# Later drain slots for the phase A output chain in the ACT, DVE and PE streams where phase A overlaps phase B

A Trainium2 kernel in raw Bass, reviewed for correctness before it was run.

## The reference

~~~python
import numpy as np
import jax
import jax.numpy as jnp
def _softmax(x, axis=-1):
    return jax.nn.softmax(x, axis=axis)
def _gelu(x):
    return jax.nn.gelu(x, approximate=True)
def _silu(x):
    return jax.nn.silu(x)
def _sigmoid(x):
    return jax.nn.sigmoid(x)
def _layernorm(x, axis=-1, eps=1e-05):
    m = jnp.mean(x, axis=axis, keepdims=True)
    v = jnp.var(x, axis=axis, keepdims=True)
    return (x - m) / jnp.sqrt(v + eps)
def _scatter_add(tgt, idx, src, axis=0):
    return tgt.at[idx].add(src)
def _segment_sum(src, seg, n):
    return jax.ops.segment_sum(src, seg, n)
kernel_name = 'mk_xattn_ffn_d2_seqx_r8_90decf'
def setup_inputs(seed: int=0):
    np.random.seed(seed)
    _w = jnp.asarray
    def _rec_inputs():
        import jax
        import jax.numpy as jnp
        _rk = jax.random.key(seed)
        x = 7.22e-05 + 1 * jax.random.normal(jax.random.fold_in(_rk, 1), (8, 128, 128), jnp.float32)
        _lenS = 128 - jax.random.randint(jax.random.fold_in(_rk, 7), (8,), 0, max(1, 128 // 4) + 1, jnp.int32)
        _lenS2 = 77 - jax.random.randint(jax.random.fold_in(_rk, 8), (8,), 0, max(1, 77 // 4) + 1, jnp.int32)
        _ctx_1024P = jax.random.normal(jax.random.fold_in(_rk, 11), (8, 16, 128), jnp.float32)
        _ctx_1024c = jax.random.dirichlet(jax.random.fold_in(_rk, 511), 0.3 * jnp.ones((16,), jnp.float32), (8, 77))
        _ctx_1024t = jnp.einsum('bsk,bkd->bsd', _ctx_1024c, _ctx_1024P)
        _ctx_1024t = _ctx_1024t * jax.lax.rsqrt(jnp.mean(jnp.square(_ctx_1024t)) + 1e-12) * 0.953939
        ctx_1024 = 4.13588e-05 + 0.999923 * (_ctx_1024t + 0.3 * jax.random.normal(jax.random.fold_in(_rk, 611), (8, 77, 128), jnp.float32))
        _validS = jnp.arange(128)[None, :] < _lenS[:, None]
        _validS2 = jnp.arange(77)[None, :] < _lenS2[:, None]
        _causal = jnp.tril(jnp.ones((128, 128), dtype=bool))
        mask_Bx1xSxS2_bk1 = jnp.broadcast_to(_validS2[:, None, None, :], (8, 1, 128, 77))
        return (x, ctx_1024, mask_Bx1xSxS2_bk1)
    x, ctx_1024, mask_Bx1xSxS2_bk1 = _rec_inputs()
    def _L0_xattn_setup():
        import jax, jax.numpy as jnp
        import numpy as np
        B, S, D, H = (4, 256, 128, 16)
        HD = D // H
        key = jax.random.key(seed)
        ks = jax.random.split(key, 12)
        scale = 1.0 / np.sqrt(D)
        inp = {'queries': jax.random.normal(ks[0], (B, S, D), jnp.float32), 'keys': jax.random.normal(ks[1], (B, S, D), jnp.float32), 'values': jax.random.normal(ks[2], (B, S, D), jnp.float32), 'mask': jax.random.randint(ks[3], (B, 1, S, S), 0, 2).astype(bool), 'Wq': jax.random.normal(ks[4], (D, D), jnp.float32) * scale, 'bq': jnp.zeros((D,), jnp.float32), 'Wk': jax.random.normal(ks[5], (D, D), jnp.float32) * scale, 'bk': jnp.zeros((D,), jnp.float32), 'Wv': jax.random.normal(ks[6], (D, D), jnp.float32) * scale, 'bv': jnp.zeros((D,), jnp.float32), 'Wo': jax.random.normal(ks[7], (D, D), jnp.float32) * scale, 'bo': jnp.zeros((D,), jnp.float32)}
        return inp
    _L0_xattn_all = _L0_xattn_setup()
    _L0_xattn_in = {k: v for k, v in _L0_xattn_all.items() if k in ('Wq', 'bq', 'Wk', 'bk', 'Wv', 'bv', 'Wo', 'bo')}
    del _L0_xattn_all
    def _L0_ffn_setup():
        import jax, jax.numpy as jnp
        import numpy as np
        TOP_K = 2
        EPS = 1e-09
        key = jax.random.key(seed)
        ks = jax.random.split(key, 6)
        B, T, D, H, E = (4, 256, 128, 256, 8)
        x = jax.random.normal(ks[0], (B, T, D), dtype=jnp.float32)
        Wg = jax.random.normal(ks[1], (E, D), dtype=jnp.float32) * 0.02
        W1 = jax.random.normal(ks[2], (E, 2 * H, D), dtype=jnp.float32) * 0.02
        b1 = jax.random.normal(ks[3], (E, 2 * H), dtype=jnp.float32) * 0.02
        Wo = jax.random.normal(ks[4], (D, H), dtype=jnp.float32) * 0.02
        bo = jax.random.normal(ks[5], (D,), dtype=jnp.float32) * 0.02
        return {'x': x, 'Wg': Wg, 'W1': W1, 'b1': b1, 'Wo': Wo, 'bo': bo}
    _L0_ffn_all = _L0_ffn_setup()
    _L0_ffn_in = {k: v for k, v in _L0_ffn_all.items() if k in ('Wg', 'W1', 'b1', 'Wo', 'bo')}
    del _L0_ffn_all
    def _L1_xattn_setup():
        import jax, jax.numpy as jnp
        import numpy as np
        DIM = 128
        NUM_HEADS = 16
        DIM_HEAD = 64
        INNER = NUM_HEADS * DIM_HEAD
        SCALE = DIM_HEAD ** (-0.5)
        def _layernorm(x, gamma, beta, eps=1e-05):
            mu = jnp.mean(x, axis=-1, keepdims=True)
            var = jnp.mean(jnp.square(x - mu), axis=-1, keepdims=True)
            return (x - mu) * jax.lax.rsqrt(var + eps) * gamma + beta
        key = jax.random.key(seed)
        ks = jax.random.split(key, 8)
        B, SQ, SK = (2, 256, 512)
        x = jax.random.normal(ks[0], (B, SQ, DIM), dtype=jnp.float32)
        context = jax.random.normal(ks[1], (B, SK, DIM), dtype=jnp.float32)
        ln_gamma = jnp.ones((DIM,), jnp.float32)
        ln_beta = jnp.zeros((DIM,), jnp.float32)
        w_q = jax.random.normal(ks[2], (DIM, INNER), dtype=jnp.float32) / np.sqrt(DIM)
        w_kv = jax.random.normal(ks[3], (DIM, 2 * INNER), dtype=jnp.float32) / np.sqrt(DIM)
        w_out = jax.random.normal(ks[4], (INNER, DIM), dtype=jnp.float32) / np.sqrt(INNER)
        b_out = jnp.zeros((DIM,), jnp.float32)
        gate = jnp.array([0.5], jnp.float32)
        return {'x': x, 'context': context, 'ln_gamma': ln_gamma, 'ln_beta': ln_beta, 'w_q': w_q, 'w_kv': w_kv, 'w_out': w_out, 'b_out': b_out, 'gate': gate}
    _L1_xattn_all = _L1_xattn_setup()
    _L1_xattn_in = {k: v for k, v in _L1_xattn_all.items() if k in ('ln_gamma', 'ln_beta', 'w_q', 'w_kv', 'w_out', 'b_out', 'gate')}
    del _L1_xattn_all
    def _L1_ffn_setup():
        import jax, jax.numpy as jnp
        import numpy as np
        B, S, H = (2, 256, 128)
        E, K, F_EXP, F_SHARED = (16, 2, 64, 128)
        key = jax.random.key(seed)
        ks = jax.random.split(key, 9)
        sc = 1.0 / np.sqrt(H)
        scf = 1.0 / np.sqrt(F_EXP)
        scfs = 1.0 / np.sqrt(F_SHARED)
        return {'x': jax.random.normal(ks[0], (B, S, H), dtype=jnp.float32), 'router_w': jax.random.normal(ks[1], (H, E), dtype=jnp.float32) * sc, 'gate_w': jax.random.normal(ks[2], (E, H, F_EXP), dtype=jnp.float32) * sc, 'up_w': jax.random.normal(ks[3], (E, H, F_EXP), dtype=jnp.float32) * sc, 'down_w': jax.random.normal(ks[4], (E, F_EXP, H), dtype=jnp.float32) * scf, 'shared_gate_w': jax.random.normal(ks[5], (H, F_SHARED), dtype=jnp.float32) * sc, 'shared_up_w': jax.random.normal(ks[6], (H, F_SHARED), dtype=jnp.float32) * sc, 'shared_down_w': jax.random.normal(ks[7], (F_SHARED, H), dtype=jnp.float32) * scfs}
    _L1_ffn_all = _L1_ffn_setup()
    _L1_ffn_in = {k: v for k, v in _L1_ffn_all.items() if k in ('router_w', 'gate_w', 'up_w', 'down_w', 'shared_gate_w', 'shared_up_w', 'shared_down_w')}
    del _L1_ffn_all
    return {'x': x, 'ctx_1024': ctx_1024, 'mask_Bx1xSxS2_bk1': mask_Bx1xSxS2_bk1, 'L0_xattn_Wq': _L0_xattn_in['Wq'], 'L0_xattn_bq': _L0_xattn_in['bq'], 'L0_xattn_Wk': _L0_xattn_in['Wk'], 'L0_xattn_bk': _L0_xattn_in['bk'], 'L0_xattn_Wv': _L0_xattn_in['Wv'], 'L0_xattn_bv': _L0_xattn_in['bv'], 'L0_xattn_Wo': _L0_xattn_in['Wo'], 'L0_xattn_bo': _L0_xattn_in['bo'], 'L0_ffn_Wg': _L0_ffn_in['Wg'], 'L0_ffn_W1': _L0_ffn_in['W1'], 'L0_ffn_b1': _L0_ffn_in['b1'], 'L0_ffn_Wo': _L0_ffn_in['Wo'], 'L0_ffn_bo': _L0_ffn_in['bo'], 'L1_xattn_ln_gamma': _L1_xattn_in['ln_gamma'], 'L1_xattn_ln_beta': _L1_xattn_in['ln_beta'], 'L1_xattn_w_q': _L1_xattn_in['w_q'], 'L1_xattn_w_kv': _L1_xattn_in['w_kv'], 'L1_xattn_w_out': _L1_xattn_in['w_out'], 'L1_xattn_b_out': _L1_xattn_in['b_out'], 'L1_xattn_gate': _L1_xattn_in['gate'], 'L1_ffn_router_w': _L1_ffn_in['router_w'], 'L1_ffn_gate_w': _L1_ffn_in['gate_w'], 'L1_ffn_up_w': _L1_ffn_in['up_w'], 'L1_ffn_down_w': _L1_ffn_in['down_w'], 'L1_ffn_shared_gate_w': _L1_ffn_in['shared_gate_w'], 'L1_ffn_shared_up_w': _L1_ffn_in['shared_up_w'], 'L1_ffn_shared_down_w': _L1_ffn_in['shared_down_w']}
def reference(x, ctx_1024, mask_Bx1xSxS2_bk1, L0_xattn_Wq, L0_xattn_bq, L0_xattn_Wk, L0_xattn_bk, L0_xattn_Wv, L0_xattn_bv, L0_xattn_Wo, L0_xattn_bo, L0_ffn_Wg, L0_ffn_W1, L0_ffn_b1, L0_ffn_Wo, L0_ffn_bo, L1_xattn_ln_gamma, L1_xattn_ln_beta, L1_xattn_w_q, L1_xattn_w_kv, L1_xattn_w_out, L1_xattn_b_out, L1_xattn_gate, L1_ffn_router_w, L1_ffn_gate_w, L1_ffn_up_w, L1_ffn_down_w, L1_ffn_shared_gate_w, L1_ffn_shared_up_w, L1_ffn_shared_down_w):
    import jax
    import jax.numpy as jnp
    def _L0_xattn_ref(queries, keys, values, mask, Wq, bq, Wk, bk, Wv, bv, Wo, bo):
        import jax, jax.numpy as jnp
        import numpy as np
        B, S, D, H = (4, 256, 128, 16)
        HD = D // H
        b, sq, d = queries.shape
        def split_heads(x):
            return x.reshape(b, x.shape[1], H, HD).transpose(0, 2, 1, 3)
        q = split_heads(queries @ Wq + bq)
        k = split_heads(keys @ Wk + bk)
        v = split_heads(values @ Wv + bv)
        scores = jnp.einsum('bhqd,bhkd->bhqk', q, k) / jnp.sqrt(jnp.float32(HD))
        scores = jnp.where(mask, jnp.float32(-1000000000000000.0), scores)
        attn = jax.nn.softmax(scores, axis=-1)
        ctx = jnp.einsum('bhqk,bhkd->bhqd', attn, v)
        ctx = ctx.transpose(0, 2, 1, 3).reshape(b, sq, d)
        return ctx @ Wo + bo
    def _L0_ffn_ref(x, Wg, W1, b1, Wo, bo):
        import jax, jax.numpy as jnp
        import numpy as np
        TOP_K = 2
        EPS = 1e-09
        E = Wg.shape[0]
        gate_logits = jnp.einsum('btd,ed->bte', x, Wg)
        gate_scores = jax.nn.softmax(gate_logits, axis=-1)
        topk_val, topk_idx = jax.lax.top_k(gate_scores, TOP_K)
        topk_val = topk_val / (topk_val.sum(axis=-1, keepdims=True) + EPS)
        comb = (jax.nn.one_hot(topk_idx, E, dtype=x.dtype) * topk_val[..., None]).sum(axis=-2)
        out = jnp.zeros_like(x)
        for e in range(E):
            h = jnp.einsum('btd,hd->bth', x, W1[e]) + b1[e]
            a, b = jnp.split(h, 2, axis=-1)
            g = a * jax.nn.sigmoid(b)
            eo = jnp.einsum('bth,dh->btd', g, Wo) + bo
            out = out + eo * comb[..., e:e + 1]
        return out
    def _L1_xattn_ref(x, context, ln_gamma, ln_beta, w_q, w_kv, w_out, b_out, gate):
        import jax, jax.numpy as jnp
        import numpy as np
        DIM = 128
        NUM_HEADS = 16
        DIM_HEAD = 64
        INNER = NUM_HEADS * DIM_HEAD
        SCALE = DIM_HEAD ** (-0.5)
        def _layernorm(x, gamma, beta, eps=1e-05):
            mu = jnp.mean(x, axis=-1, keepdims=True)
            var = jnp.mean(jnp.square(x - mu), axis=-1, keepdims=True)
            return (x - mu) * jax.lax.rsqrt(var + eps) * gamma + beta
        B, SQ, _ = x.shape
        SK = context.shape[1]
        xn = _layernorm(x, ln_gamma, ln_beta)
        q = (xn @ w_q).reshape(B, SQ, NUM_HEADS, DIM_HEAD)
        kv = context @ w_kv
        k, v = jnp.split(kv, 2, axis=-1)
        k = k.reshape(B, SK, NUM_HEADS, DIM_HEAD)
        v = v.reshape(B, SK, NUM_HEADS, DIM_HEAD)
        scores = jnp.einsum('bqhd,bkhd->bhqk', q * SCALE, k)
        attn = jax.nn.softmax(scores, axis=-1)
        out = jnp.einsum('bhqk,bkhd->bqhd', attn, v).reshape(B, SQ, INNER)
        out = out @ w_out + b_out
        return out * jnp.tanh(gate[0])
    def _L1_ffn_ref(x, router_w, gate_w, up_w, down_w, shared_gate_w, shared_up_w, shared_down_w):
        import jax, jax.numpy as jnp
        import numpy as np
        B, S, H = (2, 256, 128)
        E, K, F_EXP, F_SHARED = (16, 2, 64, 128)
        b, s, h = x.shape
        T = b * s
        x_flat = x.reshape(T, h)
        shared_out = jax.nn.silu(x @ shared_gate_w) * (x @ shared_up_w) @ shared_down_w
        router_probs = jax.nn.softmax(x_flat @ router_w, axis=-1)
        topk_probs, topk_idx = jax.lax.top_k(router_probs, K)
        coeff = jnp.einsum('tk,tke->te', topk_probs, jax.nn.one_hot(topk_idx, E, dtype=x.dtype))
        def expert_step(acc, ws):
            g, u, d, c = ws
            inter = jax.nn.silu(x_flat @ g) * (x_flat @ u)
            return (acc + inter @ d * c[:, None], None)
        routed, _ = jax.lax.scan(expert_step, jnp.zeros((T, h), dtype=x.dtype), (gate_w, up_w, down_w, coeff.T))
        return routed.reshape(b, s, h) + shared_out
    x = x + _L0_xattn_ref(_layernorm(x, axis=-1), ctx_1024, ctx_1024, mask_Bx1xSxS2_bk1, L0_xattn_Wq, L0_xattn_bq, L0_xattn_Wk, L0_xattn_bk, L0_xattn_Wv, L0_xattn_bv, L0_xattn_Wo, L0_xattn_bo)
    x = x + _L0_ffn_ref(_layernorm(x, axis=-1), L0_ffn_Wg, L0_ffn_W1, L0_ffn_b1, L0_ffn_Wo, L0_ffn_bo)
    x = x + _L1_xattn_ref(_layernorm(x, axis=-1), ctx_1024, L1_xattn_ln_gamma, L1_xattn_ln_beta, L1_xattn_w_q, L1_xattn_w_kv, L1_xattn_w_out, L1_xattn_b_out, L1_xattn_gate)
    x = x + _L1_ffn_ref(_layernorm(x, axis=-1), L1_ffn_router_w, L1_ffn_gate_w, L1_ffn_up_w, L1_ffn_down_w, L1_ffn_shared_gate_w, L1_ffn_shared_up_w, L1_ffn_shared_down_w)
    return x
_drawn_inputs = setup_inputs
def setup_inputs(seed=0):
    import zlib
    import numpy as np
    out = dict(_drawn_inputs(seed))
    spreads = {'L0_xattn_bq': (0.0, 0.1),
     'L0_xattn_bk': (0.0, 2.0),
     'L0_xattn_bv': (0.0, 0.1),
     'L0_xattn_bo': (0.0, 0.1),
     'L1_xattn_ln_gamma': (1.0, 0.6),
     'L1_xattn_ln_beta': (0.0, 0.55),
     'L1_xattn_b_out': (0.0, 0.1)}
    factors = {'L0_ffn_b1': 21.721}
    for name, (base, spread) in spreads.items():
        noise = np.random.default_rng([zlib.crc32(name.encode()), seed]).standard_normal(out[name].shape)
        drawn = base * np.exp(spread * noise) if base else spread * noise
        out[name] = jnp.asarray(drawn.astype(out[name].dtype))
    for name, factor in factors.items():
        out[name] = (out[name] * factor).astype(out[name].dtype)
    return out
~~~

## The kernel before

This version passed the check below.

Parts that the change does not touch are left out, as marked.

~~~python
from contextlib import ExitStack
import concourse.bass as bass
from concourse import mybir
B, S, D, K, H = 8, 128, 128, 77, 16
HK = H * K
KC = (HK + 127) // 128
KLAST = HK - 128 * (KC - 1)
HD = D // H
KEYS = 128 // H
OW = HD + 1
NK = B * K
NKH = NK // 2
E0, F0 = 8, 256
EP = 4
E1, F1, FS = 16, 64, 128
EI = E1 * F1
IC = (EI + FS) // 128
HEADS = [(0, 5), (5, 10), (10, 16)]
CHUNKS = [(0, 4), (4, 8), (8, 10)]
PT_BANKS_A, PT_BANKS = (3, 4, 3), (3, 4, 7)
START_A, START_B, START_C, START_D = 0, B + .5, 2 * B + 1, 3 * B + 2.5
ICHUNKS = [(0, 4), (4, 8), (8, 9)]
WIDE = 2 * EI + 2 * FS + E1
WPIECE = WIDE // B
EPS, EPS_TOP = 1e-5, 1e-9
MASKED = -1e15
BIG = 3.0e38
RC = (NK + 127) // 128
# ... lines 29 to 38 left out
def rows_of(c):
    return 128 if c < KC - 1 else KLAST
class Tile:
    def __init__(self, n, odd):
# ... lines 43 to 73 left out
def beside(tail, head):
    a, b = next(tail, None), next(head, None)
    while a is not None or b is not None:
        if b is None or (a is not None and a <= b):
            a = next(tail, None)
        else:
            b = next(head, None)
def joined(eng, phases):
# ... lines 82 to 101 left out
def build(nc, x, ctx_t, mask, w0, bv, cols, rows, w1, b1, wg, wo0, wq, wk, wv, wout, gate, gu, rsh, down,
          ident, hmask, vmask, out):
    f32, f32r, bf16, u8 = mybir.dt.float32, mybir.dt.float32r, mybir.dt.bfloat16, mybir.dt.uint8
    ALU, ACT, AX = mybir.AluOpType, mybir.ActivationFunctionType, mybir.AxisListType
    vw_dram = nc.dram_tensor("vw_scratch", [B, HK, D], f32, kind="Internal").ap()
    v_dram = nc.dram_tensor("v_scratch", [B, K, D], f32, kind="Internal").ap()
    with ExitStack() as stack:
        def sb(name, shape, dt=f32, on=stack):
            return on.enter_context(nc.sbuf_tensor(name, shape, dt))
        def sem(name):
            return stack.enter_context(nc.semaphore(name))
        bank = [stack.enter_context(nc.psum_tensor(f"bank{i}", [128, 512], f32)) for i in range(8)]
# ... lines 114 to 244 left out
        G_K, G_V, G_WQ, G_A, G_M, G_XT, G_Q, G_WG, G_B = 0, 2, 4, 6, 10, 14, 16, 18, 19
        N_B = 2 * H
        G_VW = G_B + N_B
        N_FIRST = G_VW + 4 * RC
# ... lines 249 to 433 left out
        def _(act):
            ac = nc.scalar
            srcs = {"cols": (cols_s[:, :], cols), "bv": (bv_s[:, :], bv), "ident": (id_s[:, :, :], ident), "x": (xr[:, :, :], x), "rows": (rows_s[:, :, :], rows.unsqueeze(0).broadcast_to([128, 3, D])),
                    "mask": (mask_s[:, :, :], mask), "hmask": (hmask_s[:, :], hmask),
                    "vmask": (vmask_s[:, :], vmask), "wo0": (wo0_s[:, :, :], wo0)}
            for n, (dst, src) in srcs.items():
                act.dma_start(dst, src).then_inc(load[n], 16)
            def group(g):
                act.wait_ge(first_ready[g % 8], g // 8 + 1)
                return bank[g % 8]
            loaded(act, "ctx")
            ac.activation(ctx_hi[:, :], ctx_s[:, :], ACT.Copy).then_inc(ctx_split, 1)
            loaded(act, "cols")
            for i in range(2):
                g = G_K + i
                ac.activation(k_t[:, i * NKH:(i + 1) * NKH], group(g)[:, 0:NKH], ACT.Identity,
                              bias=cols_s[:, 1:2]).then_inc(first_done[g % 8], 1)
            for i in range(2):
                g = G_V + i
                c0, c1, n = (0, RC - 1, 128) if i == 0 else (RC - 1, RC, context_rows(RC - 1))
                ac.activation(v_rows[0:n, c0:c1, :],
                              group(g)[0:n, 0:(c1 - c0) * D].rearrange("p (c d) -> p c d", d=D),
                              ACT.Copy).then_inc(first_done[g % 8], 1)
            loaded(act, "ident")
            ac.activation(idb[:, :], id_s[:, 0, :], ACT.Copy).then_inc(consts_done, 1)
            def wq_group(i):
                g = G_WQ + i
                src = group(g)[:, :].rearrange("p (c d) -> p c d", c=4)
                for h in range(2):
                    half = slice(64 * h, 64 * h + 64)
                    last = ac.activation(pair_q[half, 4 * i:4 * i + 4, h, :], src[half, :, :], ACT.Copy)
                last.then_inc(first_done[g % 8], 1)
            act.wait_ge(bd_zero, 1)
            for i in range(2):
                wq_group(i)
            loaded(act, "gate", "wout")
            ac.activation(tanh_g[:, :], gate_s[:, :], ACT.Tanh).then_inc(tanh_done, 1)
            act.wait_ge(tanh_done, 1)
            act.wait_ge(bd_zero, 2)
            for h in range(2):
                half = slice(64 * h, 64 * h + 64)
                ac.activation(pair_o[half, :, h, :], wout_s[half, :, :], ACT.Copy,
                              scale=tanh_g[half, 0:1]).then_inc(outw_done, 1)
            def high(g0, hi, i):
                ac.activation(hi[:, i * 512:(i + 1) * 512], group(g0 + i)[:, :], ACT.Copy).then_inc(hi_done, 1)
            for i in range(4):
                high(G_A, a_hi, i)
            for i in range(4):
                high(G_M, m_hi, i)
            for i in range(2):
                g = G_XT + i
                ac.activation(xn_t[:, i * 512:(i + 1) * 512], group(g)[:, :], ACT.Copy).then_inc(first_done[g % 8], 1)
            for i in range(2):
                g = G_Q + i
                ac.activation(q_t[:, i * 512:(i + 1) * 512], group(g)[:, :], ACT.Identity,
                              bias=cols_s[:, 0:1]).then_inc(first_done[g % 8], 1)
            g = G_WG
            ac.activation(wgt[:, :], group(g)[:, 0:E0], ACT.Copy).then_inc(first_done[g % 8], 1)
            for i in range(0, N_B, 2):
                g = G_B + i
                ac.activation(b_all[:, 0:4, (i // 2) * K:(i // 2) * K + K],
                              group(g)[:, 0:NKH].rearrange("p (b k) -> p b k", k=K),
                              ACT.Copy).then_inc(first_done[g % 8], 1)
            def value_rows(c, i):
                g, n = G_VW + 4 * c + i, context_rows(c)
                if i < 2 and c >= 2:
                    act.wait_ge(vw_stored[c % 2], stored_by(c - 2))
                ac.activation(vws[0:n, c % 2, i, :], group(g)[0:n, :], ACT.Copy).then_inc(vw_act, 1)
            for c in range(RC):
                value_rows(c, 0)
                value_rows(c, 2)
            def copy_probs(q, c, src, used, ready, done):
                c0, c1 = CHUNKS[c]
                if c == 0:
                    wait(act, used, q.n - 1)
                act.wait_ge(ready, q.n * 3 + c + 1)
                src = src[:, 0:(c1 - c0) * 128].rearrange("p (c q) -> p c q", q=128)
                if c < 2:
                    ins = ac.activation(pt[:, q.odd, c0:c1, :], src, ACT.Copy)
                else:
                    ac.activation(pt[:, q.odd, c0:c0 + 1, :], src[:, 0:1, :], ACT.Copy)
                    ins = ac.activation(pt[0:KLAST, q.odd, c0 + 1, :], src[0:KLAST, 1, :], ACT.Copy)
                ins.then_inc(done, 1)
            def probs_a(q, c):
                copy_probs(q, c, bank[PT_BANKS_A[c]], a_ready[6], a_pt, a_pt_done)
            def exp_a(t, g):
                h0, h1 = HEADS[g]
                act.wait_ge(a_sub, t.n * 3 + g + 1)
                cut = p[:, t.odd, :].rearrange("p (k h) -> p k h", h=H)[:, :, h0:h1]
                ac.activation(cut, cut, ACT.Exp, scale=HD ** -0.5).then_inc(a_exp, 1)
            def step_a(t):
                q1, q2 = t.back(1), t.back(2)
                q3 = t.back(3)
                late = 0 if t.live() else .4
                yield .1 + late
                if q3.live():
                    act.wait_ge(a_ready[7], q3.n * 3 + 3)
                    ac.activation(columns(xn_t, q3, S), bank[7][:, 256:384], ACT.Copy).then_inc(a_done[7], 1)
                for c in range(2):
                    yield .15
                    if q1.live():
                        probs_a(q1, c)
                yield 0.2 + late
                if q2.live():
                    act.wait_ge(a_ready[7], q2.n * 3 + 1)
                    ac.activation(ot[:, q2.odd, 0:128], bank[7][:, 0:128], ACT.Copy).then_inc(a_done[7], 1)
                yield .3
                if q1.live():
                    probs_a(q1, 2)
                yield 0.4
                if t.live():
                    exp_a(t, 0)
                yield .5
                if t.live():
                    act.wait_ge(w1t_ready, t.n + 1)
                    ac.activation(w1_hi[:, bass.ds(t.n, 1), :].rearrange("p o f -> p (o f)"), bank[5][:, :],
                                  ACT.Copy).then_inc(w1t_hi, 1)
                yield 0.6
                if t.live():
                    exp_a(t, 1)
                yield 0.7
                if t.live():
                    exp_a(t, 2)
            def router_exp(t, n, neg_sem, exp_sem):
                act.wait_ge(neg_sem, t.n + 1)
                ac.activation(ee[:, t.odd, 0:n], lg[:, 0:n], ACT.Exp, bias=neg[:, t.odd:t.odd + 1],
                              accum_out=ssum[:, t.odd:t.odd + 1]).then_inc(exp_sem, 1)
            def halves(t, there, n, used, m, hi_sem):
                act.wait_ge(there, n)
                wait(act, used, m)
                ac.activation(lhs_hi[:, t.odd, :], columns(xn_t, t, S), ACT.Copy).then_inc(hi_sem, 1)
            def tanh_b(t, e):
                act.wait_ge(b_h, t.n * E0 + e + 1)
                ac.activation(th[:, e % 4, :], bank[e % 4][:, F0:2 * F0], ACT.Tanh, scale=0.5).then_inc(b_tanh, 1)
            def step_b(ahead):
                t, q1, q2, q3 = ahead.back(1), ahead.back(2), ahead.back(3), ahead.back(4)
                yield 0
                if q1.live():
                    tanh_b(q1, 6)
                    tanh_b(q1, 7)
                yield .15
                if t.live():
                    tanh_b(t, 0)
                yield .25
                if t.live():
                    tanh_b(t, 1)
                if q2.live():
                    act.wait_ge(b_gt, q2.n + 1)
                    ac.activation(ot[:, q2.odd, :], bank[5][:, 0:256], ACT.Copy).then_inc(b_gt_done, 1)
                yield .35
                if t.live():
                    router_exp(t, E0, b_neg, b_exp)
                if ahead.live():
                    halves(ahead, a_done[7], ahead.n * 3 + 3, b_h, (ahead.n - 1) * E0, b_prep_hi)
                yield .45
                if t.live():
                    tanh_b(t, 2)
                yield .55
                if t.live():
                    tanh_b(t, 3)
                    ac.activation(columns(wide_hi, t, WPIECE), columns(wide_s, t, WPIECE), ACT.Copy).then_inc(wide_act, 1)
                yield .65
                if t.live():
                    tanh_b(t, 4)
                yield .8
                if t.live():
                    tanh_b(t, 5)
                if q3.live():
                    act.wait_ge(b_xt, q3.n + 1)
                    ac.activation(columns(xn_t, q3, S), bank[7][:, 0:128], ACT.Copy).then_inc(b_xt_done, 1)
            def before_b():
                for c in (RC - 2, RC - 1):
                    act.wait_ge(vw_stored[c % 2], stored_by(c))
                loaded(act, "gu", "rsh")
            def probs_c(q, c):
                copy_probs(q, c, bank[PT_BANKS[c]], c_y, c_pt, c_pt_done)
            def exp_c(t, g):
                h0, h1 = HEADS[g]
                act.wait_ge(c_sub, t.n * 3 + g + 1)
                cut = p[:, t.odd, h0 * K:h1 * K]
                ac.activation(cut, cut, ACT.Exp, scale=64 ** -0.5).then_inc(c_exp, 1)
            def step_c(t):
                q2, q3 = t.back(2), t.back(3)
                yield 0.3
# ... lines 618 to 665 left out
        def _(dve):
# ... lines 667 to 679 left out
            def row_var(chain, t, var_sem, twice=False):
                u = t.odd
                chain.need(t, 2)
                ve.tensor_scalar(var[:, u:u + 1], ag[:, u, 1:2], 1.0 + EPS if twice else 1.0,
                                 EPS * EPS if twice else EPS, ALU.mult, ALU.add).then_inc(var_sem, 1)
            def normed(row, t, scale_sem, xh_sem, last=None):
                u = t.odd
                dve.wait_ge(scale_sem, t.n + 1)
                n = D if last is None else D - 1
                if last is not None:
                    ve.memset(xh[:, u, D - 1:D], last)
# ... lines 691 to 706 left out
                                 ALU.subtract, ALU.mult).then_inc(xh0_done, 1)
            loaded(dve, "mask")
            ve.tensor_scalar(maskneg[:, :, :], mask_s[:, :, :], MASKED, None, ALU.mult).then_inc(consts_done, 1)
            link(ve.memset(mark[:, :], BIG))
            link(ve.memset(lg[:, :], BIG))
            n_hi = 0
            for g0, hi, lo in ((G_A, a_hi, a_lo), (G_M, m_hi, m_lo)):
                for i in range(4):
                    n_hi += 1
                    g, cut = g0 + i, slice(i * 512, (i + 1) * 512)
                    src = group(g)
                    dve.wait_ge(hi_done, n_hi)
                    ve.tensor_tensor(lo[:, cut], src[:, :], hi[:, cut].bitcast(f32),
                                     ALU.subtract).then_inc(first_done[g % 8], 1)
            for i in range(1, N_B, 2):
                g = G_B + i
                ve.tensor_copy(b_all[:, 4:8, (i // 2) * K:(i // 2) * K + K],
                               group(g)[:, 0:NKH].rearrange("p (b k) -> p b k", k=K)).then_inc(first_done[g % 8], 1)
            dve.wait_ge(bias0_done, 1)
            for c in range(RC):
                for i in (1, 3):
                    g, n = G_VW + 4 * c + i, context_rows(c)
                    if i == 1 and c >= 2:
                        dve.wait_ge(vw_stored[c % 2], stored_by(c - 2))
                    ve.tensor_copy(vws[0:n, c % 2, i, :], group(g)[0:n, :]).then_inc(vw_dve, 1)
            def maximum(t, g, scores):
                h0, h1 = HEADS[g]
                dve.wait_ge(scores, t.n * 3 + g + 1)
                ve.tensor_reduce(mx[:, t.odd, h0:h1], bank[g][:, 0:(h1 - h0) * K].rearrange("p (h k) -> p h k", k=K),
                                 AX.X, ALU.max).then_inc(scores_max, 1)
            def minus_max(t, g, first, sub, heads):
                h0, h1 = HEADS[g]
                dve.wait_ge(scores_max, (first + t.n) * 3 + g + 1)
                ve.tensor_tensor(heads[:, h0:h1, :],
                                 bank[g][:, 0:(h1 - h0) * K].rearrange("p (h k) -> p h k", k=K),
                                 mx[:, t.odd, h0:h1].unsqueeze(2).broadcast_to([128, h1 - h0, K]),
                                 ALU.subtract).then_inc(sub, 1)
            chain_o, chain_ya = Chain(dve, a_chain, 1), Chain(dve, a_chain_y, 2)
            def by_key(t):
                return p[:, t.odd, :].rearrange("p (k h) -> p h k", h=H)
            def by_head(t):
                return p[:, t.odd, :].rearrange("p (h k) -> p h k", h=H)
            def mask_values(t, c):
                c0, c1 = CHUNKS[c]
                if c == 0:
                    wait(dve, a_ready[6], t.n - 1)
                    dve.wait_ge(a_values[t.odd], t.pairs(16 * KEYS) + 16 * KEYS)
                last = c == len(CHUNKS) - 1
                for j0, j1, n in ((c0, c1, 128),) if not last else ((c0, c1 - 1, 128), (c1 - 1, c1, KLAST)):
                    ins = ve.tensor_tensor(
                        vbd[0:n, t.odd, j0:j1, :].rearrange("p c (h o) -> p c h o", o=OW)[:, :, :, 0:HD],
                        vw[0:n, t.odd, j0:j1, :].rearrange("p c (h o) -> p c h o", o=HD),
                        vmask_s[0:n, :].rearrange("p (h o) -> p h o", o=HD).unsqueeze(1)
                        .broadcast_to([n, j1 - j0, H, HD]), ALU.mult)
                ins.then_inc(a_masked, 1)
            def step_a(t):
                q = t.back(2)
                heads = bank[6][:, 0:H * OW].rearrange("p (h o) -> p h o", o=OW)
                q1, last = t.back(1), t.back(3)
                yield 0
                if q.live():
                    dve.wait_ge(a_ready[6], q.n + 1)
                    chain_o.made(ve.reciprocal(rinv[:, q.odd, :], heads[:, :, HD]))
                yield .05
                if q1.live():
                    mask_values(q1, 0)
                yield .1
                if q.live():
                    chain_o.need(q, 1)
                    ve.tensor_tensor(o_n[:, q.odd, :, :], heads[:, :, 0:HD],
                                     rinv[:, q.odd, :].unsqueeze(2).broadcast_to([128, H, HD]),
                                     ALU.mult).then_inc(a_done[6], 1)
                yield .12
                if last.live():
                    normed(tile_of(xr, last), last, a_scale, a_xh, 1.0)
                yield 0.15
                if t.live():
                    maximum(t, 0, a_scores)
                if q1.live():
                    mask_values(q1, 1)
                yield 0.2
                if t.live():
                    maximum(t, 1, a_scores)
                    wait(dve, a_pt, (t.n - 1) * 3)
                    minus_max(t, 0, 0, a_sub, by_key(t))
                yield .3
                if q1.live():
                    mask_values(q1, 2)
                if t.live():
                    maximum(t, 2, a_scores)
                late = 0 if t.live() else .1
                yield 0.45 + late
                if q.live():
                    row = tile_of(xr, q)
                    dve.wait_ge(a_ready[7], q.n * 3 + 2)
                    ve.tensor_tensor(row, bank[7][:, 128:256], row, ALU.add).then_inc(a_done[7], 1)
                if q.live():
                    dve.wait_ge(a_done[7], q.n * 3 + 2)
                yield .5 + late
                if t.live():
                    minus_max(t, 1, 0, a_sub, by_key(t))
                if q.live():
                    row_stats(chain_ya, q)
                yield 0.65
                if q.live():
                    chain_ya.need(q, 1)
                if t.live():
                    minus_max(t, 2, 0, a_sub, by_key(t))
                if q.live():
                    row_mean(chain_ya, q)
                yield .7
                if t.live():
                    dve.wait_ge(w1t_hi, t.n + 1)
                    e = bass.ds(t.n, 1)
                    ve.tensor_tensor(w1_lo[:, e, :].rearrange("p o f -> p (o f)"), bank[5][:, :],
                                     w1_hi[:, e, :].rearrange("p o f -> p (o f)").bitcast(f32),
                                     ALU.subtract).then_inc(w1t_done, 1)
                yield 0.8
                if q.live():
                    row_var(chain_ya, q, a_var)
            def before_b():
                for c in (RC - 2, RC - 1):
                    dve.wait_ge(vw_stored[c % 2], stored_by(c))
            def largest(chain, t, n):
                chain.made(ve.max(out=top[:, :], in_=lg[:, 0:n]))
            def mark_top(chain, t, neg_sem):
                chain.need(t, 2)
                ve.tensor_scalar(neg[:, t.odd:t.odd + 1], top[:, 0:1], -1.0, None, ALU.mult).then_inc(neg_sem, 1)
                chain.made(ve.tensor_copy(mark[:, 0:2], top[:, 0:2]))
            def without_top(chain, t, n):
                chain.made(ve.match_replace(out=lr[:, 0:n + 6], in_to_replace=mark[:, :],
                                            in_values=lg[:, 0:n + 6], imm_value=-BIG))
            def select(t, n, logits_done):
                ve.tensor_tensor(sel[:, 0:n], lr[:, 0:n], lg[:, 0:n], ALU.is_lt).then_inc(logits_done, 1)
            def selected(chain, t, n, logits_done, exp_sem):
                dve.wait_ge(logits_done, t.n + 1)
                dve.wait_ge(exp_sem, t.n + 1)
                chain.made(ve.tensor_tensor(es[:, 0:n], ee[:, t.odd, 0:n], sel[:, 0:n], ALU.mult))
            chain_rb, chain_yb = Chain(dve, b_chain, 10), Chain(dve, b_chain_y, 2)
            def low_half(t, hi_sem, done_sem):
                dve.wait_ge(hi_sem, t.n + 1)
                ve.tensor_tensor(lhs_lo[:, t.odd, :], columns(xn_t, t, S), lhs_hi[:, t.odd, :].bitcast(f32),
                                 ALU.subtract).then_inc(done_sem, 1)
            def gated(t, e):
                dve.wait_ge(b_tanh, t.n * E0 + e + 1)
                if e < EP:
                    wait(dve, b_part, (t.n - 1) * 2 + 1)
                else:
                    wait(dve, b_sum, (t.n - 1) * (E0 - EP) + e - EP + 1)
                ve.scalar_tensor_tensor(out=ub[:, e, :], in0=th[:, e % 4, :], scalar=1.0,
                                        in1=bank[e % 4][:, 0:F0], op0=ALU.add, op1=ALU.mult).then_inc(b_u, 1)
            def add_expert(q, k):
                if k == 0:
                    dve.wait_ge(b_acc, q.n + 1)
                    dve.wait_ge(b_u, q.n * E0 + E0)
                wait(dve, b_sum, q.n * (E0 - EP) + k)
                ve.scalar_tensor_tensor(out=gb[:, q.odd, :], in0=ub[:, EP + k, :],
                                        scalar=comb[:, q.odd, EP + k:EP + k + 1], in1=gb[:, q.odd, :],
                                        op0=ALU.mult, op1=ALU.add).then_inc(b_sum, 1)
            def step_b(ahead):
                t, q1, q2, q3 = ahead.back(1), ahead.back(2), ahead.back(3), ahead.back(4)
                yield 0
                if q1.live():
                    gated(q1, 6)
                if q3.live():
                    dve.wait_ge(b_y_done, q3.n + 1)
                if q1.live():
                    gated(q1, 7)
                if q3.live():
                    row_stats(chain_yb, q3)
                yield .15
                if t.live():
                    dve.wait_ge(b_lg, t.n + 1)
                    chain_rb.made(ve.tensor_copy(lg[:, 0:E0], bank[4][:, 0:E0]))
                if q3.live():
                    chain_yb.need(q3, 1)
                yield .2
                if t.live():
                    chain_rb.need(t, 1)
                    gated(t, 0)
                    largest(chain_rb, t, E0)
# ... lines 888 to 1068 left out
        def _(pe):
# ... lines 1070 to 1113 left out
                    pe.wait_ge(outw_done, 2)
                for i in range(4):
                    dst = group(g0 + i)
                    for c in range(2):
                        j = 2 * i + c
                        last = te.matmul(dst[:, c * 256:(c + 1) * 256], lhs_w[:, j, :],
                                         rhs_w[:, j, :, :].rearrange("p h d -> p (h d)"), start=True, stop=True)
                    ready(last, g0 + i)
            loaded(pe, "ident")
            for i in range(2):
                dst = group(G_XT + i)
                for c in range(4):
                    pe.wait_ge(xh0_done, 4 * i + c + 1)
                    last = te.transpose(dst[:, c * 128:(c + 1) * 128], xh0[:, 4 * i + c, :], id_s[:, 0, :])
                ready(last, G_XT + i)
            for i in range(2):
                dst = group(G_Q + i)
                pe.wait_ge(first_done[(G_XT + i) % 8], (G_XT + i) // 8 + 1)
                ready(te.matmul(dst[:, :], w0_s[:, 0, :], xn_t[:, i * 512:(i + 1) * 512], start=True, stop=True),
                      G_Q + i)
            pe.wait_ge(wg_done, 1)
            ready(te.transpose(group(G_WG)[:, 0:E0], wg_s[:, :], id_s[0:E0, 0, 0:E0]), G_WG)
            pe.wait_ge(ctx_split, 2)
            for i in range(4):
                pe.wait_ge(first_done[(G_A + i) % 8], (G_A + i) // 8 + 1)
            for h in range(H):
                for i in range(2):
                    g = G_B + 2 * h + i
                    cut = slice(h * D, h * D + D)
                    ready(mm3(group(g)[:, 0:NKH], a_hi[:, cut], a_lo[:, cut],
                              ctx_hi[:, i * NKH:(i + 1) * NKH], ctx_lo[:, i * NKH:(i + 1) * NKH]), g)
            for i in range(4):
                pe.wait_ge(first_done[(G_M + i) % 8], (G_M + i) // 8 + 1)
            for c in range(RC):
                n = context_rows(c)
                lines = slice(128 * c, 128 * c + n)
                for i in range(4):
                    g, cut = G_VW + 4 * c + i, slice(i * 512, (i + 1) * 512)
                    dst = group(g)[0:n, :]
                    if i % 2:
                        taken_by[g] = vw_dve, 2 * c + i // 2 + 1
                    else:
                        taken_by[g] = vw_act, 2 * c + i // 2 + 1
                    ready(mm3(dst, ctx_hi[:, lines], ctx_lo[:, lines], m_hi[:, cut], m_lo[:, cut]), g)
            pe.wait_ge(consts_done, 2)
            pe.wait_ge(ones_done, 2)
            def empty(t, i):
                taken(t, *taken_by[max(g for g in taken_by if g % 8 == i)])
            def taken(t, sem, value):
                if isinstance(t.n, int) and t.n == 0:
                    pe.wait_ge(sem, value)
            def scores_a(t, g):
                h0, h1 = HEADS[g]
                dst = bank[g][:, 0:(h1 - h0) * K]
                wait(pe, a_sub, (t.n - 1) * 3 + g + 1)
                empty(t, g)
                te.matmul(dst, lhs[:, t.odd, :], kbd[:, t.odd, h0 * K:h1 * K], start=True, stop=False)
                te.matmul(dst.rearrange("p (h k) -> p h k", k=K), idb[:, :],
                          maskneg[:, bass.ds(t.n, 1), :].broadcast_to([128, h1 - h0, K]),
                          start=False, stop=True).then_inc(a_scores, 1)
            def probs(q, c, banks, ready, done):
                c0, c1 = CHUNKS[c]
                before = c - 1 - banks[:c][::-1].index(banks[c]) if banks[c] in banks[:c] else None
                if before is not None:
                    pe.wait_ge(done, q.n * 3 + before + 1)
                else:
                    wait(pe, done, (q.n - 1) * 3 + 3 - banks[::-1].index(banks[c]))
                dst = bank[banks[c]]
                for j in range(c0, c1):
                    m = rows_of(j)
                    last = te.transpose(dst[0:m, (j - c0) * 128:(j - c0 + 1) * 128],
                                        p[:, q.odd, j * 128:j * 128 + m], id_s[:, 0, :])
                last.then_inc(ready, 1)
            def step_a(t):
                q1, q2, q3 = t.back(1), t.back(2), t.back(3)
                def probs_a(c):
                    if q1.live():
                        if c == 0:
                            pe.wait_ge(a_exp, q1.n * 3 + 3)
                        empty(q1, PT_BANKS_A[c])
                        probs(q1, c, PT_BANKS_A, a_pt, a_pt_done)
                yield 0
                if t.live():
                    pe.wait_ge(a_prep, t.n + 1)
                    scores_a(t, 0)
                yield .05
                probs_a(0)
                yield .08
                if t.live():
                    scores_a(t, 1)
                late = 0 if t.live() else .4
                yield .1 + late
                if q3.live():
                    pe.wait_ge(a_xh, q3.n + 1)
                    te.transpose(bank[7][:, 256:384], xh[:, q3.odd, :], id_s[:, 0, :]).then_inc(a_ready[7], 1)
                yield .12
                probs_a(1)
                yield .15 + late
                if q2.live():
                    pe.wait_ge(a_done[6], q2.n + 1)
                    wait(pe, a_done[7], q2.n * 3)
                    empty(q2, 7)
                    te.transpose(bank[7][:, 0:128], o_n[:, q2.odd, :, :].rearrange("p h o -> p (h o)"),
                                 id_s[:, 0, :]).then_inc(a_ready[7], 1)
                yield .25
                if t.live():
                    scores_a(t, 2)
                yield .27
                probs_a(2)
                yield .3
                if t.live():
                    pe.wait_ge(w1_done, t.n + 1)
                    wait(pe, w1t_done, t.n)
                    empty(t, 5)
                    for j in range(4):
                        last = te.transpose(bank[5][:, j * 128:(j + 1) * 128], w1f[:, j, :], id_s[:, 0, :])
                    last.then_inc(w1t_ready, 1)
                yield .32 + late
                if q2.live():
                    pe.wait_ge(a_done[7], q2.n * 3 + 1)
                    te.matmul(bank[7][:, 128:256], ot[:, q2.odd, 0:128], w0_s[:, 3, :],
                              start=True, stop=True).then_inc(a_ready[7], 1)
                for c in range(len(CHUNKS)):
                    yield .55 + .1 * c
                    if q1.live():
                        if c == 0:
                            pe.wait_ge(a_masked, (q1.n + 1) * len(CHUNKS))
                            wait(pe, a_done[6], q1.n)
                        pe.wait_ge(a_pt_done, q1.n * 3 + c + 1)
                        for j in range(*CHUNKS[c]):
                            m = rows_of(j)
                            last = te.matmul(bank[6][:, 0:H * OW], pt[0:m, q1.odd, j, :], vbd[0:m, q1.odd, j, :],
                                             start=(j == 0), stop=(j == KC - 1))
                        if c == len(CHUNKS) - 1:
                            last.then_inc(a_ready[6], 1)
            def before_b():
                pe.wait_ge(first_done[G_WG % 8], G_WG // 8 + 1)
                pe.wait_ge(w1t_done, B)
                loaded(pe, "wo0")
            def experts(t, e0, e1):
                for e in range(e0, e1):
                    if e < 3:
                        taken(t, a_sub, (B - 1) * 3 + e + 1)
                    elif e == 3:
                        taken(t, a_pt_done, B * 3)
                    wait(pe, b_u, t.n * E0 + e - 3)
                    mm3(bank[e % 4][:, :], lhs_hi[:, t.odd, :], lhs_lo[:, t.odd, :], w1_hi[:, e, :],
                        w1_lo[:, e, :]).then_inc(b_h, 1)
            def step_b(t):
                q2, q3 = t.back(2), t.back(3)
                yield .05
                if t.live():
                    pe.wait_ge(b_prep, t.n + 1)
                    taken(t, a_pt_done, (B - 1) * 3 + 2)
                    wait(pe, b_lg_done, t.n)
                    te.matmul(bank[4][:, 0:E0], lhs_hi[:, t.odd, :].bitcast(f32), wgt[:, :], start=True, stop=False)
                    te.matmul(bank[4][:, 0:E0], lhs_lo[:, t.odd, :].bitcast(f32), wgt[:, :], start=False,
                              stop=True).then_inc(b_lg, 1)
                    experts(t, 0, 1)
                yield .2
                if t.live():
                    experts(t, 1, 2)
                if q2.live():
                    pe.wait_ge(b_sum, (q2.n + 1) * (E0 - EP))
                    wait(pe, b_gt_done, q2.n)
                    for c in range(2):
                        last = te.transpose(bank[5][:, c * 128:(c + 1) * 128],
                                            gb[:, q2.odd, c * 128:(c + 1) * 128], id_s[:, 0, :])
                    last.then_inc(b_gt, 1)
                yield .35
                if t.live():
                    experts(t, 2, 3)
                yield .5
                if t.live():
                    experts(t, 3, 4)
                if q2.live():
                    pe.wait_ge(b_gt_done, q2.n + 1)
                    wait(pe, b_y_done, q2.n)
                    taken(q2, a_done[6], B)
                    te.matmul(bank[6][:, 0:D], ot[:, q2.odd, 0:128], wo0_s[:, 0, :], start=True, stop=False)
                    te.matmul(bank[6][:, 0:D], ot[:, q2.odd, 128:256], wo0_s[:, 1, :], start=False,
# ... lines 1295 to 1418 left out
def kernel(x, ctx_1024, mask_Bx1xSxS2_bk1, L0_xattn_Wq, L0_xattn_bq, L0_xattn_Wk, L0_xattn_bk, L0_xattn_Wv,
# ... lines 1420 to 1459 left out
    for name, a in arrays.items():
        a = np.ascontiguousarray(a)
        feeds[name + "_in"] = a
        args[name] = nc.dram_tensor(name + "_in", a.shape, mybir.dt.from_np(a.dtype), kind="ExternalInput").ap()
    args["out"] = nc.dram_tensor("out_0", (B, S, D), mybir.dt.float32, kind="ExternalOutput").ap()
# ... lines 1465 to 1467 left out
~~~

## The change

Phase A (first cross attention) drains its last tiles while phase B (first mixture FFN) fills, and each engine's stream is merged by the positions that the step generators yield. The change moves the drain-step projection, residual and transpose work later: by 0.6 instead of 0.4 on ACT and PE, and by 0.2 instead of 0.1 on DVE. The first expert matmuls and tanh calls of phase B then issue ahead of phase A work that is still waiting on its serial chain. Steps with a live tile keep `late = 0`, so the steady loop does not change.

~~~diff
--- before.py
+++ after.py
@@ -523,9 +523,9 @@
                 ac.activation(cut, cut, ACT.Exp, scale=HD ** -0.5).then_inc(a_exp, 1)
             def step_a(t):
                 q1, q2 = t.back(1), t.back(2)
                 q3 = t.back(3)
-                late = 0 if t.live() else .4
+                late = 0 if t.live() else .6
                 yield .1 + late
                 if q3.live():
                     act.wait_ge(a_ready[7], q3.n * 3 + 3)
                     ac.activation(columns(xn_t, q3, S), bank[7][:, 256:384], ACT.Copy).then_inc(a_done[7], 1)
@@ -793,9 +793,9 @@
                 if q1.live():
                     mask_values(q1, 2)
                 if t.live():
                     maximum(t, 2, a_scores)
-                late = 0 if t.live() else .1
+                late = 0 if t.live() else .2
                 yield 0.45 + late
                 if q.live():
                     row = tile_of(xr, q)
                     dve.wait_ge(a_ready[7], q.n * 3 + 2)
@@ -1200,9 +1200,9 @@
                 probs_a(0)
                 yield .08
                 if t.live():
                     scores_a(t, 1)
-                late = 0 if t.live() else .4
+                late = 0 if t.live() else .6
                 yield .1 + late
                 if q3.live():
                     pe.wait_ge(a_xh, q3.n + 1)
                     te.transpose(bank[7][:, 256:384], xh[:, q3.odd, :], id_s[:, 0, :]).then_inc(a_ready[7], 1)
~~~

## The check

The check is the build for the chip, then a run in the instruction-level simulator with its race detector on. The run must end, and the outputs must be finite and agree with the reference within bounds. The ways it can end:

A. it passes
B. a data race: two accesses to the same memory (SBUF, PSUM or DRAM) that nothing orders, a PSUM bank conflict among them
C. a semaphore race: a wait that different increments can meet, or an increment or clear that is not ordered with a wait and can change what the wait sees
D. deadlock or hang: instructions wait on each other for ever, whether the build finds the cycle, the simulator stops, or the run times out
E. NaN or inf turns up in an output or on the way
F. wrong values: finite, but they differ from the reference by more than the check allows
G. a read of memory that was never written or still holds another tile's data, or an access out of bounds
H. the build refuses the kernel: no space, an operand or instruction that the hardware rules do not allow, or a check of the builder such as low-precision accumulation
I. the chip stops the program with an error

## The review, before the run

Only instruction order can change. No operand, semaphore, count or buffer is edited. `late` is nonzero only for t = 8, 9, 10, so the risk is a cycle between in-order streams, or a hazard that the old order hid. `joined` is not shown. Positions are taken as start + step + yield, with phase B at 8.5 on ACT and DVE. PE's B is taken one step later, since its `t` equals their `ahead.back(1)`.

**Bank 7 chain at t = 9 (q2 = 7, q3 = 6), the riskiest.**
- PE 9.70: transpose of xh6, `a_ready[7]` = 21.
- ACT 9.70: xn_t copy, `a_done[7]` = 21.
- PE 9.75: transpose of o_n7 after `wait(pe, a_done[7], q2.n * 3)` = 21, giving 22.
- ACT 9.80: ot copy, giving `a_done[7]` = 22.
- PE 9.92: projection, giving `a_ready[7]` = 23.
- DVE 9.65: residual add, waiting for 23.

The DVE wait sits before its producer in position, by .27 now against .17 before. Nothing ahead of PE 9.92 or ACT 9.80 may therefore need DVE work placed after 9.65.

- PE B work ahead of 9.92 is logits 0 and experts 0, 1 and 2. `wait(pe, b_u, t.n * E0 + e - 3)` has targets -3, -2 and -1, which the helper must skip. The `taken` waits are on `a_sub` 22 to 24 and `a_pt_done` 23, all from tile 7 in step 8 or earlier.
- `b_prep` ≥ 1 needs `low_half(0)`, whose DVE position is hidden. In the passing version DVE blocked at 9.55 on PE 9.72, which already stood behind logits 0 and expert 1. So `low_half(0)` precedes 9.55, and it still precedes 9.65.
- ACT B work ahead of 9.80 is `tanh_b(0,0)` at 9.65 and `tanh_b(0,1)` at 9.75. They need only `b_h` 1 and 2.
- `router_exp` needs `b_neg` from a later DVE instruction and would close a cycle, but it sits at 9.85, after the ot copy at 9.80. This is the thinnest margin.

**t = 8.** PE has no B work before 9.5. On ACT the A copies move to 8.7 and 8.8, still ahead of `halves(0)` at 8.85. The hidden place of ACT's `before_b` could now precede more of A. It waits on value-row stores and on the gu/rsh loads, which show no tie to A's drain.

**t = 10.** The xh7 transpose and xn_t7 copy move to 10.7, behind `tanh_b(0,6)`, `(0,7)`, `(1,0)`, logits 1 and expert (1,0). Their own waits concern tiles 0 and 1 only: `halves(1)` asks `a_done[7]` ≥ 6, and expert (1,0) asks `b_u` ≥ 5. None needs tile 7's transpose or xn_t copy.

**Ties.** PE 9.7 meets expert 1, and DVE 9.65 and 9.7 meet the logits copy and `gated(0,0)`. Either order is free of a cycle, so float rounding does not matter.

**PSUM.** Bank 7 stays serial through `a_ready[7]`, `a_done[7]` and `a_xh`. The PSUM skill page calls for guarding by bank and quadrant, and these waits cover the whole bank. Bank 4 is released by `a_pt_done` 23, bank 3 by 24, banks 0–2 by `a_sub` and bank 6 by `a_done[6]` = B. All are explicit waits, not accidents of order.

**Semaphores.** `a_done[7]` still receives ot, residual, xn_t per tile, ending at 24. Each increment depends on the previous one, so no wait can be met by a different increment.

**SBUF.** ot, xh and o_n are reused or retired only after work placed later. The logits copy now precedes `row_stats` of tile 7; `lg` and the statistics are separate, and the chains use separate semaphores. `th` reuse is held by `b_u` through the expert matmuls.

**Numerics, shapes, initialisation.** Unchanged; each instruction reads the same data.

Least trust: ACT near 9.8, where the ot copy must stay ahead of `router_exp`, together with the unseen merge code.

A 91%, B 2%, C 1%, D 5%, E 0%, F 0.5%, G 0.5%, H 0%, I 0%.

Forecast: A.

## The result

The version deadlocked.

~~~text
DeadlockException: Deadlock detected!
simulate(): machine quiescent with 39 timeline(s) still parked — deadlock:
  core 0 I-1016: parked on SemWait { wait: SyncWait { sync_type: semaphore, id: 181, ant_name: Some("b_h"), wait_mode: sem_ge_imm, wait_value: Some(1), wait_reg: None }, receive_overhead_ns: 8 }
  core 0 I-1018: parked on DeviceAcquire { device: Engine { engine: Activation, component: WAIT_STAGE }, role: OTHER, parts: DeviceParts { mask: 65535, mode: 0 } }
  core 0 I-1020: parked on DeviceAcquire { device: Engine { engine: Activation, component: WAIT_STAGE }, role: OTHER, parts: DeviceParts { mask: 65535, mode: 0 } }
  core 0 I-2017: parked on SemWait { wait: SyncWait { sync_type: semaphore, id: 171, ant_name: Some("a_ready7"), wait_mode: sem_ge_imm, wait_value: Some(20), wait_reg: None }, receive_overhead_ns: 7 }
  core 0 I-2019: parked on DeviceAcquire { device: Engine { engine: DVE, component: WAIT_STAGE }, role: OTHER, parts: DeviceParts { mask: 65535, mode: 0 } }
  core 0 I-3891: parked on DeviceAcquire { device: Engine { engine: PE, component: WAIT_STAGE }, role: OTHER, parts: DeviceParts { mask: 65535, mode: 0 } }
  core 0 I-3891: parked on SemWait { wait: SyncWait { sync_type: semaphore, id: 164, ant_name: Some("a_pt_done"), wait_mode: sem_ge_imm, wait_value: Some(23), wait_reg: None }, receive_overhead_ns: 29 }
  core 0 I-3892: parked on DeviceAcquire { device: Engine { engine: PE, component: WAIT_STAGE }, role: OTHER, parts: DeviceParts { mask: 65535, mode: 0 } }
  core 0 I-3894: parked on DeviceAcquire { device: Engine { engine: PE, component: WAIT_STAGE }, role: OTHER, parts: DeviceParts { mask: 65535, mode: 0 } }
  core 0 I-3895: parked on DeviceAcquire { device: Engine { engine: PE, component: WAIT_STAGE }, role: OTHER, parts: DeviceParts { mask: 65535, mode: 0 } }
  core 0 I-3896: parked on DeviceAcquire { device: Engine { engine: PE, component: WAIT_STAGE }, role: OTHER, parts: DeviceParts { mask: 65535, mode: 0 } }
  core 0 I-3898: parked on DeviceAcquire { device: Engine { engine: PE, component: WAIT_STAGE }, role: OTHER, parts: DeviceParts { mask: 65535, mode: 0 } }
  core 0 I-3900: parked on DeviceAcquire { device: Engine { engine: PE, component: WAIT_STAGE }, role: OTHER, parts: DeviceParts { mask: 65535, mode: 0 } }
  core 0 I-3901: parked on DeviceAcquire { device: Engine { engine: PE, component: WAIT_STAGE }, role: OTHER, parts: DeviceParts { mask: 65535, mode: 0 } }
  core 0 I-3906: parked on DeviceAcquire { device: Engine { engine: PE, component: WAIT
~~~

## The repair

A later version passed the same check. Against the failing version:

~~~diff
--- before.py
+++ after.py
@@ -12,19 +12,19 @@
 NKH = NK // 2
 E0, F0 = 8, 256
 EP = 4
 E1, F1, FS = 16, 64, 128
 EI = E1 * F1
 IC = (EI + FS) // 128
 HEADS = [(0, 5), (5, 10), (10, 16)]
 CHUNKS = [(0, 4), (4, 8), (8, 10)]
 PT_BANKS_A, PT_BANKS = (3, 4, 3), (3, 4, 7)
-START_A, START_B, START_C, START_D = 0, B + .5, 2 * B + 1, 3 * B + 2.5
+START_A, START_B, START_C, START_D = 0, B + .7, 2 * B + 1.2, 3 * B + 2.7
 ICHUNKS = [(0, 4), (4, 8), (8, 9)]
 WIDE = 2 * EI + 2 * FS + E1
 WPIECE = WIDE // B
 EPS, EPS_TOP = 1e-5, 1e-9
 MASKED = -1e15
 BIG = 3.0e38
 RC = (NK + 127) // 128
 def context_rows(c):
     return min(128, NK - 128 * c)
@@ -518,19 +518,19 @@
                 copy_probs(q, c, bank[PT_BANKS_A[c]], a_ready[6], a_pt, a_pt_done)
             def exp_a(t, g):
                 h0, h1 = HEADS[g]
                 act.wait_ge(a_sub, t.n * 3 + g + 1)
                 cut = p[:, t.odd, :].rearrange("p (k h) -> p k h", h=H)[:, :, h0:h1]
                 ac.activation(cut, cut, ACT.Exp, scale=HD ** -0.5).then_inc(a_exp, 1)
             def step_a(t):
                 q1, q2 = t.back(1), t.back(2)
                 q3 = t.back(3)
-                late = 0 if t.live() else .6
+                late = 0 if t.live() else .4
                 yield .1 + late
                 if q3.live():
                     act.wait_ge(a_ready[7], q3.n * 3 + 3)
                     ac.activation(columns(xn_t, q3, S), bank[7][:, 256:384], ACT.Copy).then_inc(a_done[7], 1)
                 for c in range(2):
                     yield .15
                     if q1.live():
                         probs_a(q1, c)
                 yield 0.2 + late
@@ -788,19 +788,19 @@
                 if t.live():
                     maximum(t, 1, a_scores)
                     wait(dve, a_pt, (t.n - 1) * 3)
                     minus_max(t, 0, 0, a_sub, by_key(t))
                 yield .3
                 if q1.live():
                     mask_values(q1, 2)
                 if t.live():
                     maximum(t, 2, a_scores)
-                late = 0 if t.live() else .2
+                late = 0 if t.live() else .1
                 yield 0.45 + late
                 if q.live():
                     row = tile_of(xr, q)
                     dve.wait_ge(a_ready[7], q.n * 3 + 2)
                     ve.tensor_tensor(row, bank[7][:, 128:256], row, ALU.add).then_inc(a_done[7], 1)
                 if q.live():
                     dve.wait_ge(a_done[7], q.n * 3 + 2)
                 yield .5 + late
                 if t.live():
@@ -1195,19 +1195,19 @@
                 yield 0
                 if t.live():
                     pe.wait_ge(a_prep, t.n + 1)
                     scores_a(t, 0)
                 yield .05
                 probs_a(0)
                 yield .08
                 if t.live():
                     scores_a(t, 1)
-                late = 0 if t.live() else .6
+                late = 0 if t.live() else .4
                 yield .1 + late
                 if q3.live():
                     pe.wait_ge(a_xh, q3.n + 1)
                     te.transpose(bank[7][:, 256:384], xh[:, q3.odd, :], id_s[:, 0, :]).then_inc(a_ready[7], 1)
                 yield .12
                 probs_a(1)
                 yield .15 + late
                 if q2.live():
                     pe.wait_ge(a_done[6], q2.n + 1)
~~~

## Which parts matter

Each of these was run through the same check:

- only the part of the repair at lines 21 to 21 (from `START_A, START_B, START_C, START_D = 0, B + .5, 2 * B + 1, 3 * B + 2.5`) of the failing version: passed the check
- only the part of the repair at lines 527 to 527 (from `late = 0 if t.live() else .6`) of the failing version: deadlocked, as before
- only the part of the repair at lines 797 to 797 (from `late = 0 if t.live() else .2`) of the failing version: deadlocked, as before
- only the part of the repair at lines 1204 to 1204 (from `late = 0 if t.live() else .6`) of the failing version: deadlocked, as before

## Why

The fault is a wait cycle caused by issue order. The semaphores and their counts are unchanged.

**How positions order a stream.** `beside` compares only the pending yield of each generator. A large yield therefore holds back everything after it in the same generator, even parts with smaller numbers.

- On PE, step_a yields `.1 + late` before `yield .12` and `probs_a(1)`.
- On ACT, step_a yields `.1 + late` before the `for c in range(2)` loop that calls `probs_a(q1, c)`.

In step t = 8 `t` itself is not live, so `late` is .6 and both blocks move from 8.5 to 8.7. They hold tile 7's probability transposes and copies (q1 = 7).

**Where phase B stands.** `joined` is left out. The message fits phase B's tile 0 standing at `START_B` = 8.5, with ACT and DVE running `ahead` one step earlier. PE's logits are then at 8.55 and ACT's `tanh_b(t, 0)` is at 8.65. Both came after 8.5 in the old version, and both come before 8.7 now.

**PE's cycle.** In PE's order `probs_a(0)` for tile 7 comes first, then logits 0, then `probs_a(1)`.
- Logits 0 executes `taken(t, a_pt_done, (B - 1) * 3 + 2)`, that is 23, the value in the message.
- Increment 23 comes from ACT's copy of chunk 1 of tile 7.
- That copy waits for `a_pt` = 7·3 + 1 + 1 = 23, raised by PE's own `probs_a(1)`, which now stands after the waiter.

**ACT's cycle.** In ACT's order `tanh_b(0, 0)` comes first, then the copies of tile 7.
- The tanh waits for `b_h` ≥ 1, as printed.
- PE's expert 0 raises it, and that stands behind logits 0, which waits for `a_pt_done` 23.
- ACT's copy of chunk 1 would raise 23, but it stands after the tanh.

**Why 23 is the logits wait.** Tile 7's value matmul for chunk 1 also asks for 23. It stands after tile 6's projection in step_a, however, and that projection raises `a_ready[7]` to 6·3 + 2 = 20. DVE is parked on exactly 20, so PE had not got that far. DVE's residual add is a victim: its producer stands behind PE's block, and neither cycle passes through it.

**The repair.** The start line alone (`START_B` = `B + .7`, with `START_C` and `START_D` moved along) passed, with all three `late` values left at their new settings. PE's logits move to 8.75 and ACT's tanh to 8.85. A's blocks at 8.7 precede them again, so both holders stand before their waiters. This cures the order; it does not silence the check.

The single reverts agree:
- PE's `.6` back to `.4` leaves ACT's cycle, and it deadlocked.
- ACT's `.6` back to `.4` leaves PE's cycle, and it deadlocked.
- DVE's `.2` back to `.1` touches neither, and it deadlocked.

The three `late` reverts are not needed beside the new start. Reverting PE and ACT together with DVE left at `.2` should also break both cycles (not run).

**Not settled.** The `START_C` and `START_D` moves share the repaired line and were not tried apart. They keep the old spacing between phases (8.5 and 9.5), and neither cycle involves phase C or D. The exact position arithmetic in `joined` is inferred.

## On a chip

Yes, the chip would hang: each engine runs its own instruction stream and these waits can never be met, which the Trainium skill ("Debugging Trainium Hangs") lists as a usual cause of kernel-level hangs. PE would not escape by reordering, since the skill's TensorE page says only LDWEIGHTS is pulled ahead. This rests on those pages and the code; no chip run is shown.

## The review in hindsight

Two steps went wrong. The first is "PE's B is taken one step later, since its `t` equals their `ahead.back(1)`". The same relation is met if ACT and DVE start one step earlier, which puts tile 0 of phase B at 8.5. `joined` is left out, so the alignment could not be read, but only one of the two readings was traced. It led to "PE has no B work before 9.5", and to calling `a_pt_done` 23 the product of "step 8 or earlier", as though step 8 had to come first.

The second could be checked in printed code. For t = 8 the review says "the A copies move to 8.7 and 8.8" and compares them with `halves(0)` and `before_b`, not with `tanh_b(0, 0)`. It does not list what else the 8.7 yield holds back. `beside` looks at one pending yield per generator, so ACT's `probs_a(q1, c)` and PE's `probs_a(1)` move as well.

With those two points, `taken(t, a_pt_done, (B - 1) * 3 + 2)` at 8.55 against PE's `probs_a(1)` at 8.7 shows the cycle on PE alone. The review had already computed the value 23. The place it trusted least, ACT near 9.8, was one step late and concerned `router_exp`, which is in neither cycle. It also named the unseen merge code, and the offset it misjudged does lie there. Deadlock got 5%.

## What to carry to other kernels

When streams are merged by positions that generators yield, a later position holds back everything after it in that generator, not only the block it labels. After moving one, write out each engine's new order at the overlap and check that every cross-phase wait, here `taken(t, a_pt_done, ...)`, still has its producers ahead of it on its own engine, and that no producer on another engine stands behind a wait that depends on it. Where the phase offset cannot be read, trace every alignment that fits. One such move can make more than one cycle: here reverting any one engine's offset alone still deadlocked.
